# Dynamic 3x3 filtering, truncated Hartley mode mixing, and Gaussian blurring

A Trainium2 kernel in raw Bass, and a series of changes to it. Each change is traced through the code, then its result is given.

The sync queue loads eight images into the two-slot `x_ring`; TensorE projects their rows onto frequency and edge columns (`stage1`, PSUM banks 0 to 3), ScalarE copies these to `y_sb`, and `stage2` projects the other image axis into PSUM bank 4, which ScalarE copies to `data`. VectorE builds the per-image filter and combines it with `data` into `xht`, and GpSimd accumulates a batch blur of `xht` in `acc`. After all images, `odd_even` fills `mixin`, TensorE mixes channels with `w_sb`, and `to_modes`, `to_columns` and `to_rows` turn each mixed image back into pixels, which the sync queue stores from the two-slot `rows`. Loops run as a short prologue and `Fori` bodies over two slots. Every hand-over between engines is a semaphore count such as `s1_done`, `y_out`, `data_out` or `out_done`.

## The inputs

The reference program's inputs, by name, type and shape:

~~~text
x: float32 [8, 32, 128, 128]
L0_conv_conv_w: float32 [72, 32]
L0_conv_bn_gamma: float32 [72]
L0_conv_bn_beta: float32 [72]
L0_conv_bn_mean: float32 [72]
L0_conv_bn_var: float32 [72]
L0_conv_lamb_l: float32 [32]
L0_conv_lamb_h: float32 [32]
L0_conv_inside_all: float32 [32, 1, 1]
L1_conv_w1: float32 [32, 32, 20, 20]
~~~

## The kernel

This version passes the check below.

~~~python
from contextlib import ExitStack
import numpy as np
import concourse.bass as bass
from concourse import mybir
N, C, H = 8, 32, 128
MODES = 20
GROUPS, TAPS = 8, 9
J, Q, S = 4, 3, 2
SQ = S * Q
NP = SQ * 2 * J + 2 * J
NU = 2 * MODES + 4
NEDGE = 2 * (S * MODES + 1)
NDATA = SQ * NU + 2 * NEDGE
KT = TAPS + 1
KROWS = KT * J
PLANE = SQ * MODES
ND, NA, NB = 2 * PLANE, 3 * SQ * 8, 4 * PLANE
NTERM = 9
HALF = 33
NW = 2 * HALF
NF = 21 * 2
TRIPLES = 11
BPAD = 32
O_LT, O_RU, O_RE = 0, NP, NP + S * 2 * NU
O_BAS = O_RE + NEDGE
O_BT = O_BAS + 3 * PLANE
O_BC = O_BT + N * N
O_TW = O_BC + Q * C
O_LH = O_TW + NW
NC128 = O_LH + 3 * H
O_TAB = 0
O_MA = ND + NA + NB
O_MB, O_MC = O_MA + H, O_MA + 2 * H
O_PICK = O_MA + 3 * H
NC40 = O_PICK + GROUPS * TAPS
P_L, P_H, P_IN = 0, C, 2 * C
P_GAMMA = 3 * C
P_BETA, P_MEAN, P_VAR = P_GAMMA + GROUPS, P_GAMMA + 2 * GROUPS, P_GAMMA + 3 * GROUPS
NPAR = P_GAMMA + 4 * GROUPS
def frequency(s, j, q):
    a = min(Q * j + q, MODES // 2)
    return a if s == 0 else (MODES - a) % MODES
def column(s, b):
    return b if s == 0 else (MODES - b) % MODES
def blur_matrix(n):
    k = np.exp(-0.5 * np.arange(-4, 5, dtype=np.float32) ** 2)
    k = (k / k.sum()).astype(np.float64)
    m = np.zeros((n, n))
    for o in range(n):
        for i in range(9):
            m[o, min(max(o + i - 4, 0), n - 1)] += k[i]
    return m
def constants():
    th = 2 * np.pi / H
    h = np.arange(H)
    e1, e2 = np.zeros(H), np.zeros(H)
    e1[1], e1[H - 1] = 1, -1
    e2[H - 2], e2[0] = 1, -1
    lt = np.zeros((H, NP))
    ru = np.zeros((H, S, 2, NU))
    re = np.zeros((H, NEDGE))
    basis = np.zeros((3, S, Q, MODES))
    for s in range(S):
        for q in range(Q):
            for j in range(J):
                a = frequency(s, j, q)
                lt[:, ((s * Q + q) * 2) * J + j] = np.cos(th * a * h)
                lt[:, ((s * Q + q) * 2 + 1) * J + j] = np.sin(th * a * h)
        for b in range(MODES):
            bb = column(s, b)
            c, sn = np.cos(th * bb * h), np.sin(th * bb * h)
            ru[:, s, 0, b], ru[:, s, 0, MODES + b] = c, sn
            ru[:, s, 1, b], ru[:, s, 1, MODES + b] = -sn, c
            re[:, s * MODES + b], re[:, NEDGE // 2 + s * MODES + b] = c, sn
            basis[:, s, :, b] = np.array([1, np.cos(th * bb), np.sin(th * bb)])[:, None]
        ru[:, s, 0, 2 * MODES], ru[:, s, 0, 2 * MODES + 1] = e1, e2
        ru[:, s, 1, 2 * MODES + 2], ru[:, s, 1, 2 * MODES + 3] = e1, e2
    lt[:, NP - 2 * J:NP - J], lt[:, NP - J:] = e1[:, None], e2[:, None]
    re[:, NEDGE // 2 - 1], re[:, NEDGE - 1] = e1, e2
    d = np.zeros((KT, J, 2, S, Q, MODES))
    e = np.zeros((KT, J, 4, S, Q, MODES))
    f = np.zeros((KT, J, 3, S, Q, 8))
    for j in range(J):
        for s in range(S):
            for q in range(Q):
                a = frequency(s, j, q)
                ea = np.exp(1j * th * a)
                for b in range(MODES):
                    bb = column(s, b)
                    eb = np.exp(1j * th * bb)
                    g = 1 - 1j * np.conj(ea) * np.conj(eb)
                    for di in (-1, 0, 1):
                        for dj in (-1, 0, 1):
                            t = (di + 1) * 3 + dj + 1
                            k = g * ea ** di * eb ** dj
                            d[t, j, 0, s, q, b], d[t, j, 1, s, q, b] = k.real, k.imag
                            if di:
                                r = 0 if di < 0 else 2
                                z = g * (1 if di < 0 else ea) * eb ** dj
                                e[t, j, r, s, q, b], e[t, j, r + 1, s, q, b] = z.real, z.imag
                    if a == 0 and bb == 0:
                        d[TAPS, j, 0, s, q, b] = 1
                for di in (-1, 0, 1):
                    for dj in (-1, 1):
                        t, r = (di + 1) * 3 + dj + 1, (0 if dj < 0 else 1)
                        parts = [(r, ea ** di), (2 + r, -1j * ea ** di)]
                        if di:
                            parts.append((4 + (0 if di < 0 else 2) + r, 1 if di < 0 else ea))
                        for k, z in parts:
                            m = ([z, -1j * z * np.conj(ea), -z * np.conj(ea)] if dj < 0
                                 else [-1j * np.conj(ea) * z, z, 1j * z])
                            f[t, j, :, s, q, k] = np.real(m)
    table = np.concatenate([d.reshape(KROWS, ND), f.reshape(KROWS, NA), e.reshape(KROWS, NB)], 1)
    kept = np.concatenate([np.arange(HALF), np.arange(H - HALF, H)])
    tw = np.zeros((2, 2, BPAD, H))
    for b in range(MODES):
        tw[0, 0, b], tw[0, 1, b] = np.cos(th * h * b), -np.sin(th * h * (b + 1))
        tw[1, 0, b], tw[1, 1, b] = -np.sin(th * h * b), -np.cos(th * h * (b + 1))
    rows = blur_matrix(H)
    tw = (tw.reshape(128, H) @ rows.T)[:, kept] * (0.5 / (H * H))
    tw[:, HALF] = 0
    lh = np.zeros((3, 128, H))
    for s in range(3):
        for a in range(MODES + 1):
            lh[s, s * NF + 2 * a] = rows @ np.cos(th * h * a)
            lh[s, s * NF + 2 * a + 1] = rows @ np.sin(th * h * a)
    wide = np.zeros((128, NC128), np.float32)
    wide[:, O_LT:O_RU] = lt
    wide[:, O_RU:O_RE] = ru.reshape(H, -1)
    wide[:, O_RE:O_BAS] = re
    wide[:, O_BAS:O_BT] = basis.reshape(1, -1)
    wide[:, O_BT:O_BC] = blur_matrix(N).T.reshape(1, -1)
    wide[:Q * C, O_BC:O_TW] = np.kron(np.eye(Q), blur_matrix(C).T)
    wide[:, O_TW:O_LH] = tw
    wide[:, O_LH:] = lh.transpose(1, 0, 2).reshape(128, -1)
    t, own = np.arange(KROWS) // J, np.kron(np.arange(KROWS) % J, 1)[:, None] == (np.arange(128) // C)[None]
    narrow = np.zeros((KROWS, NC40), np.float32)
    narrow[:, O_TAB:O_MA] = table
    narrow[:, O_MA:O_MB] = own * (t < TAPS)[:, None]
    narrow[:, O_MB:O_MC] = own * (t == TAPS // 2)[:, None]
    narrow[:, O_MC:O_PICK] = -1.0 * own * (t == TAPS)[:, None]
    narrow[:, O_PICK:] = np.tile(t[:, None] == np.arange(TAPS)[None], (1, GROUPS))
    return wide, narrow
def hartley_conv_kernel(nc, x, wide, narrow, params, conv_wt, mix_w, out):
    fp32 = mybir.dt.float32
    ALU = mybir.AluOpType
    ACT = mybir.ActivationFunctionType
    AX = mybir.AxisListType
    HC = C // 2
    G1 = 8
    NG1 = C // G1
    def view(ap, *dims):
        return bass.AP(tensor=ap.tensor, offset=ap.offset, ap=[ap.ap[0], *[list(d) for d in dims]])
    def from_(n, least):
        return not isinstance(n, int) or n >= least
    ctx = ExitStack()
    with ctx:
        def sb(name, shape):
            return ctx.enter_context(nc.sbuf_tensor(name, shape, fp32))
        def sem(name):
            return ctx.enter_context(nc.semaphore(name))
        x_ring = sb("x_ring", [H, 2, C, H])
        k_wide = sb("k_wide", [128, NC128])
        k_narrow = sb("k_narrow", [KROWS, NC40])
        par = sb("par", [KROWS, NPAR])
        conv_sb = sb("conv_sb", [C, GROUPS * TAPS])
        w_sb = sb("w_sb", [128, S, Q * MODES, C])
        y_sb = sb("y_sb", [H, NP, C])
        data = sb("data", [128, 2, NDATA])
        pooled = sb("pooled", [C, 1])
        bn = sb("bn", [KROWS, 2, GROUPS])
        gain = sb("gain", [KROWS, 3, C])
        pick = sb("pick", [KROWS, GROUPS, TAPS])
        kb_mul = sb("kb_mul", [KROWS, 128])
        kb_add = sb("kb_add", [KROWS, 128])
        kb_tmp = sb("kb_tmp", [KROWS, 128])
        kb = sb("kb", [KROWS, 128])
        lf_all = sb("lf_all", [KROWS, GROUPS * TAPS])
        lf = sb("lf", [KROWS, GROUPS])
        lf_bn = sb("lf_bn", [KROWS, GROUPS])
        lf_tanh = sb("lf_tanh", [KROWS, GROUPS])
        prod_a = sb("prod_a", [128, 3 * SQ, 8])
        coef_a = sb("coef_a", [128, 3 * SQ])
        terms = sb("terms", [128, NTERM, PLANE])
        xht = sb("xht", [128, 2, PLANE])
        spread = sb("spread", [128, N, PLANE])
        acc = sb("acc", [128, N, PLANE])
        mixin = sb("mixin", [128, Q * MODES, J, 3, N])
        mixed = sb("mixed", [Q * C, N, S * J, BPAD])
        mixed_n = sb("mixed_n", [Q * C, 2, S * J, 4 * BPAD])
        modes = sb("modes", [128, 2, C + 1, NF])
        cols = sb("cols", [3 * NF, 2, TRIPLES, NW])
        rows = sb("rows", [H, 2, C, H])
        ps = ctx.enter_context(nc.psum_tensor("ps", [128, 8, 512], fp32))
        consts_in, params_in, narrow_in, rest_in, weights_in = map(
            sem, ("consts_in", "params_in", "narrow_in", "rest_in", "weights_in"))
        x_in = [sem(f"x_in{i}") for i in range(4)]
        s1_done, y_out, s2_done, pool_done, data_out = map(
            sem, ("s1_done", "y_out", "s2_done", "pool_done", "data_out"))
        setup, root_done, lf_done, k_step, bn_done, tanh_done, kb_done = map(
            sem, ("setup", "root_done", "lf_done", "k_step", "bn_done", "tanh_done", "kb_done"))
        coef_done, coef_used, f_step, xht_done, spread_done, acc_done = map(
            sem, ("coef_done", "coef_used", "f_step", "xht_done", "spread_done", "acc_done"))
        zeroed, eo_dve, eo_pool, mix_done, mixed_act, mixed_dve = map(
            sem, ("zeroed", "eo_dve", "eo_pool", "mix_done", "mixed_act", "mixed_dve"))
        pick_done, tr_done, modes_act, modes_dve, t_done, cols_act, cols_dve = map(
            sem, ("pick_done", "tr_done", "modes_act", "modes_dve", "t_done", "cols_act", "cols_dve"))
        f_done, rows_act, rows_dve = map(sem, ("f_done", "rows_act", "rows_dve"))
        out_done = [sem(f"out_done{i}") for i in range(2)]
        B_DATA, B_LF, B_COEF = 4, 5, 6
        B_TR, B_T, B_F = 3, 5, (7, 0, 1)
        K_LINKS, F_LINKS = 3, 3
        wide_row = k_wide[:, 0:1]
        def const(offset, *dims, rows_=128):
            return view(k_wide[0:rows_, offset:offset + 1], *dims)
        block = ctx.enter_context(nc.Block())
        CHUNKS = [(s, t, (6 if t == 0 else (5 if s < 2 else 4))) for s in range(3) for t in (0, 6)]
        @block.sync
        def _(sp):
            def load(n, u):
                for half in range(2):
                    if from_(n, 2):
                        sp.wait_ge(s1_done, (n - 2) * NG1 + (half + 1) * NG1 // 2)
                    sp.dma_start(x_ring[:, u, half * HC:(half + 1) * HC, :],
                                 x[n, half * HC:(half + 1) * HC, :, :].rearrange("c h w -> h c w")
                                 ).then_inc(x_in[2 * u + half], 16)
            sp.dma_start(k_wide[:, 0:O_BAS], wide[:, 0:O_BAS]).then_inc(consts_in, 16)
            load(0, 0)
            sp.dma_start(par[:, :], params).then_inc(params_in, 16)
            sp.dma_start(conv_sb[:, :], conv_wt).then_inc(params_in, 16)
            sp.dma_start(k_narrow[:, :], narrow).then_inc(narrow_in, 16)
            sp.dma_start(k_wide[:, O_BAS:], wide[:, O_BAS:]).then_inc(rest_in, 16)
            load(1, 1)
            for n in range(2, N):
                load(n, n % 2)
            sp.dma_start(w_sb[:, :, :, :], mix_w).then_inc(weights_in, 16)
            def store(n, u):
                sp.wait_ge(rows_act, n * 3 + 3)
                sp.wait_ge(rows_dve, n * 3 + 3)
                dst = out[bass.ds(n, 1), :, :, :] if not isinstance(n, int) else out[n:n + 1, :, :, :]
                sp.dma_start(dst.rearrange("a c h w -> h (a c) w"), rows[:, u, :, :]).then_inc(out_done[u], 16)
            with sp.Fori(0, N // 2) as it:
                for u in range(2):
                    store(it * 2 + u, u)
            for u in range(2):
                sp.wait_ge(out_done[u], 16 * (N // 2))
        @block.tensor
        def _(pe):
            def stage1(n, it, u):
                for g in range(NG1):
                    if g % 2 == 0:
                        pe.wait_ge(x_in[2 * u + g // 2], it * 16 + 16)
                    if from_(n, 1):
                        pe.wait_ge(y_out, (n - 1) * NG1 + g + 1)
                    for i in range(G1):
                        last = nc.tensor.matmul(ps[:, g, i * NP:(i + 1) * NP], x_ring[:, u, g * G1 + i, :],
                                                const(O_LT, (1, NP)), start=True, stop=True)
                    last.then_inc(s1_done, 1)
            def coefficients(m):
                pe.wait_ge(kb_done, m + 1)
                if from_(m, 1):
                    pe.wait_ge(coef_used, m)
                nc.tensor.matmul(ps[:, B_COEF, 0:ND + NA], kb[:, :], k_narrow[:, 0:ND + NA], start=True, stop=True)
                nc.tensor.matmul(ps[:, B_COEF + 1, 0:NB], kb[:, :], k_narrow[:, ND + NA:O_MA],
                                 start=True, stop=True).then_inc(coef_done, 1)
            def stage2(n):
                pe.wait_ge(y_out, (n + 1) * NG1)
                if from_(n, 1):
                    pe.wait_ge(data_out, n)
                for sq in range(SQ):
                    for cs in range(2):
                        nc.tensor.matmul(ps[:, B_DATA, sq * NU:(sq + 1) * NU],
                                         y_sb[:, (sq * 2 + cs) * J:(sq * 2 + cs + 1) * J, :],
                                         const(O_RU + ((sq // Q) * 2 + cs) * NU, (1, NU)),
                                         start=(cs == 0), stop=(cs == 1))
                for r in range(2):
                    at = SQ * NU + r * NEDGE
                    last = nc.tensor.matmul(ps[:, B_DATA, at:at + NEDGE],
                                            y_sb[:, NP - 2 * J + r * J:NP - J + r * J, :],
                                            const(O_RE, (1, NEDGE)), start=True, stop=True)
                last.then_inc(s2_done, 1)
            def filter_logits(n):
                if not from_(n, 1):
                    pe.wait_ge(params_in, 32)
                pe.wait_ge(pool_done, n + 1)
                if from_(n, 1):
                    pe.wait_ge(k_step, (n - 1) * K_LINKS + 1)
                nc.tensor.matmul(ps[0:KROWS, B_LF, 0:GROUPS * TAPS], view(pooled[:, 0:1], (0, KROWS)),
                                 conv_sb[:, :], start=True, stop=True).then_inc(lf_done, 1)
            def load_step(n, it, u):
                stage1(n, it, u)
                if from_(n, 1):
                    coefficients(n - 1)
                stage2(n)
                filter_logits(n)
            pe.wait_ge(consts_in, 16)
            for u in range(2):
                load_step(u, 0, u)
            with pe.Fori(1, N // 2) as it:
                for u in range(2):
                    load_step(it * 2 + u, it, u)
            coefficients(N - 1)
            pe.wait_ge(weights_in, 16)
            pe.wait_ge(rest_in, 16)
            pe.wait_ge(eo_dve, 1)
            pe.wait_ge(eo_pool, 3)
            for b in range(MODES):
                for q in range(Q):
                    at = (b % 8) * 2 * J * N
                    for s in range(S):
                        last = nc.tensor.matmul(
                            view(ps[q * C:(q + 1) * C, b // 8, at:at + 1], (1, 2 * J * N)),
                            w_sb[:, s, q * MODES + b, :],
                            mixin[:, q * MODES + b, :, 1 - s:3 - s, :], start=(s == 0), stop=(s == 1))
                if b % 8 == 7 or b == MODES - 1:
                    last.then_inc(mix_done, 1)
            def to_modes(n, u):
                pe.wait_ge(pick_done, n + 1)
                if from_(n, 1):
                    pe.wait_ge(modes_act, n)
                    pe.wait_ge(modes_dve, n)
                for sj in range(S * J):
                    last = nc.tensor.matmul(
                        view(ps[:, B_TR + sj // J, (sj % J) * Q * C:(sj % J) * Q * C + 1], (1, Q * C)),
                        mixed_n[:, u, sj, :],
                        const(O_BC, (1, Q * C), rows_=Q * C), start=True, stop=True)
                last.then_inc(tr_done, 1)
            def to_columns(n, u):
                pe.wait_ge(modes_act, n + 1)
                pe.wait_ge(modes_dve, n + 1)
                if from_(n, 1):
                    pe.wait_ge(cols_act, n)
                    pe.wait_ge(cols_dve, n)
                for t in range(TRIPLES):
                    last = nc.tensor.matmul(ps[0:3 * NF, B_T + t // 6, (t % 6) * NW:(t % 6 + 1) * NW],
                                            modes[:, u, 3 * t:3 * t + 3, :], const(O_TW, (1, NW)),
                                            start=True, stop=True)
                    if t in (5, TRIPLES - 1):
                        last.then_inc(t_done, 1)
            def to_rows(n, u):
                pe.wait_ge(cols_act, n + 1)
                pe.wait_ge(cols_dve, n + 1)
                for k, (s, t, nt) in enumerate(CHUNKS):
                    if k >= 3:
                        pe.wait_ge(rows_dve if k % 2 == 0 else rows_act, n * 3 + (k - 3) // 2 + 1)
                    elif from_(n, 1):
                        pe.wait_ge(rows_dve if k % 2 == 0 else rows_act, (n - 1) * 3 + (k + 3) // 2 + 1)
                    nc.tensor.matmul(ps[:, B_F[k % 3], 0:nt * NW],
                                     const(O_LH + s * H, (1, H), rows_=3 * NF), cols[:, u, t:t + nt, :],
                                     start=True, stop=True).then_inc(f_done, 1)
            pe.wait_ge(mixed_act, 1)
            pe.wait_ge(mixed_dve, 1)
            to_modes(0, 0)
            to_modes(1, 1)
            to_columns(0, 0)
            for n in (1, 2):
                to_modes(n + 1, (n + 1) % 2)
                to_columns(n, n % 2)
                to_rows(n - 1, (n - 1) % 2)
            with pe.Fori(1, 3) as it:
                for u in (1, 0):
                    n = it * 2 + (2 - u)
                    to_modes(n + 1, 1 - u)
                    to_columns(n, u)
                    to_rows(n - 1, 1 - u)
            to_columns(N - 1, 1)
            to_rows(N - 2, 0)
            to_rows(N - 1, 1)
        def place_modes(copy, quadrants, u, sem_done):
            for quad in quadrants:
                cs, v = quad // 2, quad % 2
                part = slice(32 * quad, 32 * quad + 32)
                copy(view(modes[part, u, 0, 2 * v + cs:2 * v + cs + 1], (2, MODES // 2 + 1), (NF, C)),
                     view(ps[part, B_TR, 0:1], (C, MODES // 2 + 1), (1, C)))
                top = 2 * (MODES - 1 + v) + cs
                last = copy(view(modes[part, u, 0, top:top + 1], (-2, MODES // 2 - 1), (NF, C)),
                            view(ps[part, B_TR + 1, C:C + 1], (C, MODES // 2 - 1), (1, C)))
            last.then_inc(sem_done, 1)
        def place_rows(copy, k, u):
            s, t, nt = CHUNKS[k]
            return copy(view(rows[:, u, 3 * t + s, 0:1], (3 * H, nt), (H - HALF, 2), (1, HALF)),
                        view(ps[:, B_F[k % 3], 0:1], (NW, nt), (HALF, 2), (1, HALF)))
        def unmix(copy, bank):
            b0, nb = bank * 8, min(8, MODES - bank * 8)
            copy(view(mixed[:, 0, 0, b0:b0 + 1], (BPAD, J), (S * J * BPAD, N), (1, nb)),
                 view(ps[0:Q * C, bank, 0:1], (2 * N, J), (1, N), (2 * J * N, nb)))
            skip = 0
            if bank == 0:
                skip = 1
                copy(view(mixed[:, 0, J, 0:1], (BPAD, J), (S * J * BPAD, N)),
                     view(ps[0:Q * C, 0, N:N + 1], (2 * N, J), (1, N)))
            first, at = MODES - b0 - skip, N + skip * 2 * J * N
            return copy(view(mixed[:, 0, J, first:first + 1], (BPAD, J), (S * J * BPAD, N), (-1, nb - skip)),
                        view(ps[0:Q * C, bank, at:at + 1], (2 * N, J), (1, N), (2 * J * N, nb - skip)))
        def odd_even(tt, j, e):
            part = slice(C * j, C * j + C)
            half = Q * MODES
            a = view(acc[part, 0, 0:1], (1, half), (PLANE, N))
            b = view(acc[part, 0, half:half + 1], (1, half), (PLANE, N))
            o = view(mixin[part, 0, j, e, 0:1], (J * 3 * N, half), (1, N))
            if e == 1:
                return tt(o, a, b, ALU.add)
            return tt(o, *((a, b) if e == 0 else (b, a)), ALU.subtract)
        @block.scalar
        def _(act):
            act.wait_ge(setup, 1)
            nc.scalar.activation(bn[:, 0, :], bn[:, 1, :], ACT.Sqrt).then_inc(root_done, 1)
            def load_step(n, it, u):
                for g in range(NG1):
                    act.wait_ge(s1_done, n * NG1 + g + 1)
                    nc.scalar.copy(view(y_sb[:, 0, g * G1:g * G1 + 1], (1, G1), (C, NP)),
                                   view(ps[:, g, 0:1], (NP, G1), (1, NP))).then_inc(y_out, 1)
                act.wait_ge(s2_done, n + 1)
                nc.scalar.mul(pooled[:, :], ps[0:C, B_DATA, 0:1], 1.0 / (H * H)).then_inc(pool_done, 1)
                nc.scalar.copy(data[:, u, :], ps[:, B_DATA, 0:NDATA]).then_inc(data_out, 1)
                act.wait_ge(bn_done, n + 1)
                nc.scalar.activation(lf_tanh[:, :], lf_bn[:, :], ACT.Tanh).then_inc(tanh_done, 1)
            for u in range(2):
                load_step(u, 0, u)
            with act.Fori(1, N // 2) as it:
                for u in range(2):
                    load_step(it * 2 + u, it, u)
            act.wait_ge(zeroed, 1)
            act.wait_ge(mix_done, 1)
            unmix(nc.scalar.copy, 0)
            act.wait_ge(mix_done, 3)
            unmix(nc.scalar.copy, 2).then_inc(mixed_act, 1)
            def modes_step(n, u):
                act.wait_ge(tr_done, n + 1)
                place_modes(nc.scalar.copy, (0, 1), u, modes_act)
            def cols_step(n, u):
                act.wait_ge(t_done, n * 2 + 1)
                nc.scalar.copy(cols[:, u, 0:6, :], ps[0:3 * NF, B_T, 0:6 * NW]).then_inc(cols_act, 1)
            def rows_step(n, u):
                for k in (0, 2, 4):
                    act.wait_ge(f_done, n * 6 + k + 1)
                    if k == 0 and from_(n, 2):
                        act.wait_ge(out_done[u], ((n - u) // 2 if isinstance(n, int) else 0) * 16)
                    place_rows(nc.scalar.copy, k, u).then_inc(rows_act, 1)
            act.wait_ge(zeroed, 2)
            modes_step(0, 0)
            modes_step(1, 1)
            cols_step(0, 0)
            for n in (1, 2):
                modes_step(n + 1, (n + 1) % 2)
                cols_step(n, n % 2)
                rows_step(n - 1, (n - 1) % 2)
            with act.Fori(1, 3) as it:
                for u in (1, 0):
                    n = it * 2 + (2 - u)
                    modes_step(n + 1, 1 - u)
                    cols_step(n, u)
                    act.wait_ge(out_done[1 - u], it * 16)
                    rows_step(n - 1, 1 - u)
            cols_step(N - 1, 1)
            rows_step(N - 2, 0)
            rows_step(N - 1, 1)
        @block.vector
        def _(dve):
            tt, tr = nc.vector.tensor_tensor, nc.vector.tensor_reduce
            dve.wait_ge(params_in, 32)
            dve.wait_ge(narrow_in, 16)
            par_g = [par[:, o:o + GROUPS] for o in (P_GAMMA, P_BETA, P_MEAN, P_VAR)]
            nc.vector.tensor_scalar(bn[:, 1, :], par_g[3], 1e-5, None, ALU.add).then_inc(setup, 1)
            nc.vector.scalar_tensor_tensor(gain[:, 0, :], par[:, P_IN:P_IN + C], 1.0, par[:, P_L:P_L + C],
                                           op0=ALU.add, op1=ALU.mult)
            tt(gain[:, 1, :], par[:, P_IN:P_IN + C], par[:, P_L:P_L + C], ALU.mult)
            nc.vector.tensor_scalar(gain[:, 2, :], par[:, P_H:P_H + C], 1.0, None, ALU.add).then_inc(setup, 1)
            dve.wait_ge(root_done, 1)
            nc.vector.reciprocal(lf[:, :], bn[:, 0, :]).then_inc(setup, 1)
            dve.wait_ge(setup, 3)
            def gains(i):
                return view(gain[:, i, 0:1], (0, J), (1, C))
            tt(bn[:, 0, :], par_g[0], lf[:, :], ALU.mult).then_inc(setup, 1)
            tt(view(kb_mul[:, 0:1], (C, J), (1, C)), gains(0),
               view(k_narrow[:, O_MA:O_MA + 1], (C, J), (1, C)), ALU.mult)
            tt(view(kb_add[:, 0:1], (C, J), (1, C)), gains(1),
               view(k_narrow[:, O_MC:O_MC + 1], (C, J), (1, C)), ALU.mult)
            tt(view(kb_tmp[:, 0:1], (C, J), (1, C)), gains(2),
               view(k_narrow[:, O_MB:O_MB + 1], (C, J), (1, C)), ALU.mult).then_inc(setup, 1)
            dve.wait_ge(setup, 5)
            tt(kb_add[:, :], kb_add[:, :], kb_tmp[:, :], ALU.add)
            tt(pick[:, :, :], view(bn[:, 0, 0:1], (1, GROUPS), (0, TAPS)),
               view(k_narrow[:, O_PICK:O_PICK + 1], (TAPS, GROUPS), (1, TAPS)), ALU.mult)
            tt(lf_bn[:, :], par_g[2], bn[:, 0, :], ALU.mult).then_inc(setup, 1)
            dve.wait_ge(setup, 6)
            tt(bn[:, 1, :], par_g[1], lf_bn[:, :], ALU.subtract).then_inc(setup, 1)
            dve.wait_ge(setup, 7)
            def taps(n):
                base = n * K_LINKS
                dve.wait_ge(lf_done, n + 1)
                tt(lf_all[:, :], ps[0:KROWS, B_LF, 0:GROUPS * TAPS],
                   view(pick[:, 0, 0:1], (1, GROUPS * TAPS)), ALU.mult).then_inc(k_step, 1)
                dve.wait_ge(k_step, base + 1)
                tr(lf[:, :], view(lf_all[:, 0:1], (TAPS, GROUPS), (1, TAPS)), AX.X, ALU.add).then_inc(k_step, 1)
                dve.wait_ge(k_step, base + 2)
                tt(lf_bn[:, :], lf[:, :], bn[:, 1, :], ALU.add).then_inc(bn_done, 1)
                dve.wait_ge(tanh_done, n + 1)
                tt(view(kb_tmp[:, 0:1], (C, J), (J, GROUPS), (1, C // GROUPS)),
                   view(lf_tanh[:, 0:1], (0, J), (1, GROUPS), (0, C // GROUPS)),
                   view(kb_mul[:, 0:1], (C, J), (J, GROUPS), (1, C // GROUPS)), ALU.mult).then_inc(k_step, 1)
                dve.wait_ge(k_step, base + 3)
                tt(kb[:, :], kb_tmp[:, :], kb_add[:, :], ALU.add).then_inc(kb_done, 1)
            def combine(m, u):
                base = m * F_LINKS
                entry = lambda at, *dims: view(data[:, u, at:at + 1], *dims)
                low = lambda at, *dims: view(ps[:, B_COEF, at:at + 1], *dims)
                edge = SQ * NU
                dve.wait_ge(coef_done, m + 1)
                dve.wait_ge(data_out, m + 1)
                tt(view(prod_a[:, 0, 0:1], (8 * SQ, 3), (8, SQ), (1, 4)), entry(2 * MODES, (0, 3), (NU, SQ), (1, 4)),
                   low(ND, (8 * SQ, 3), (8, SQ), (1, 4)), ALU.mult)
                tt(view(prod_a[:, 0, 4:5], (8, 3 * SQ), (1, 4)),
                   entry(edge + NEDGE // 2 - 1, (0, 3 * SQ), (NEDGE // 2, 4)),
                   low(ND + 4, (8, 3 * SQ), (1, 4)), ALU.mult).then_inc(f_step, 1)
                tt(view(terms[:, 0, 0:1], (MODES, SQ), (PLANE, 2), (1, MODES)),
                   entry(0, (NU, SQ), (MODES, 2), (1, MODES)),
                   low(0, (MODES, SQ), (PLANE, 2), (1, MODES)), ALU.mult)
                for s in range(S):
                    at = s * Q * MODES
                    last = tt(view(terms[:, 2, at:at + 1], (PLANE, 4), (MODES, Q), (1, MODES)),
                              entry(edge + s * MODES, (NEDGE // 2, 4), (0, Q), (1, MODES)),
                              view(ps[:, B_COEF + 1, at:at + 1], (PLANE, 4), (MODES, Q), (1, MODES)), ALU.mult)
                last.then_inc(coef_used, 1)
                dve.wait_ge(f_step, base + 1)
                tr(coef_a[:, :], prod_a[:, :, :], AX.X, ALU.add).then_inc(f_step, 1)
                dve.wait_ge(f_step, base + 2)
                tt(view(terms[:, 6, 0:1], (MODES, 3 * SQ), (1, MODES)), view(coef_a[:, 0:1], (1, 3 * SQ), (0, MODES)),
                   const(O_BAS, (MODES, 3 * SQ), (1, MODES)), ALU.mult).then_inc(f_step, 1)
                dve.wait_ge(f_step, base + 3)
                if from_(m, 2):
                    dve.wait_ge(acc_done, m - 1)
                tr(xht[:, u, :], view(terms[:, 0, 0:1], (1, PLANE), (PLANE, NTERM)), AX.X, ALU.add).then_inc(xht_done, 1)
            def load_step(n, it, u):
                if from_(n, 1):
                    combine(n - 1, 1 - u)
                taps(n)
            dve.wait_ge(rest_in, 16)
            for u in range(2):
                load_step(u, 0, u)
            with dve.Fori(1, N // 2) as it:
                for u in range(2):
                    load_step(it * 2 + u, it, u)
            combine(N - 1, 1)
            dve.wait_ge(acc_done, N)
            dve.wait_ge(zeroed, 1)
            for j in (0, 1, 2):
                for e in range(3):
                    last = odd_even(tt, j, e)
            last.then_inc(eo_dve, 1)
            dve.wait_ge(mix_done, 2)
            unmix(nc.vector.tensor_copy, 1).then_inc(mixed_dve, 1)
            def modes_step(n, u):
                dve.wait_ge(tr_done, n + 1)
                place_modes(nc.vector.tensor_copy, (2, 3), u, modes_dve)
            def cols_step(n, u):
                dve.wait_ge(t_done, n * 2 + 2)
                nc.vector.tensor_copy(cols[:, u, 6:TRIPLES, :],
                                      ps[0:3 * NF, B_T + 1, 0:(TRIPLES - 6) * NW]).then_inc(cols_dve, 1)
            def rows_step(n, u):
                for k in (1, 3, 5):
                    dve.wait_ge(f_done, n * 6 + k + 1)
                    place_rows(nc.vector.tensor_copy, k, u).then_inc(rows_dve, 1)
            dve.wait_ge(zeroed, 2)
            modes_step(0, 0)
            modes_step(1, 1)
            cols_step(0, 0)
            for n in (1, 2):
                modes_step(n + 1, (n + 1) % 2)
                cols_step(n, n % 2)
                rows_step(n - 1, (n - 1) % 2)
            with dve.Fori(1, 3) as it:
                for u in (1, 0):
                    n = it * 2 + (2 - u)
                    modes_step(n + 1, 1 - u)
                    cols_step(n, u)
                    dve.wait_ge(out_done[1 - u], it * 16)
                    rows_step(n - 1, 1 - u)
            cols_step(N - 1, 1)
            for n in (N - 2, N - 1):
                dve.wait_ge(out_done[n % 2], (n // 2) * 16)
                rows_step(n, n % 2)
        @block.gpsimd
        def _(pool):
            tt = nc.gpsimd.tensor_tensor
            nc.gpsimd.memset(mixin[:, :, :, :, :], 0.0)
            nc.gpsimd.memset(mixed[:, :, :, :], 0.0).then_inc(zeroed, 1)
            nc.gpsimd.memset(modes[:, :, :, :], 0.0)
            nc.gpsimd.memset(rows[:, :, :, :], 0.0).then_inc(zeroed, 1)
            pool.wait_ge(rest_in, 16)
            def spread_step(n, u):
                pool.wait_ge(xht_done, n + 1)
                src = view(xht[:, u, 0:1], (0, N), (1, PLANE))
                if isinstance(n, int):
                    at = k_wide[:, O_BT + n * N:O_BT + n * N + 1]
                else:
                    at = k_wide[:, bass.ds(n * N + O_BT, 1)]
                weight = view(at, (1, N), (0, PLANE))
                if not from_(n, 1):
                    tt(acc[:, :, :], src, weight, ALU.mult).then_inc(acc_done, 1)
                    return
                pool.wait_ge(acc_done, n)
                tt(spread[:, :, :], src, weight, ALU.mult).then_inc(spread_done, 1)
                pool.wait_ge(spread_done, n)
                tt(acc[:, :, :], acc[:, :, :], spread[:, :, :], ALU.add).then_inc(acc_done, 1)
            for u in range(2):
                spread_step(u, u)
            with pool.Fori(1, N // 2) as it:
                for u in range(2):
                    spread_step(it * 2 + u, u)
            pool.wait_ge(acc_done, N)
            pool.wait_ge(zeroed, 2)
            for e in range(3):
                odd_even(tt, 3, e).then_inc(eo_pool, 1)
            pool.wait_ge(eo_pool, 3)
            def pick_step(n, u):
                if from_(n, 2):
                    pool.wait_ge(tr_done, n - 1)
                src = mixed[:, n, :, :] if isinstance(n, int) else mixed[:, bass.ds(n, 1), :, :]
                nc.gpsimd.tensor_copy(view(mixed_n[:, u, 0, 0:1], (4 * BPAD, S * J), (BPAD, 4), (1, BPAD)),
                                      view(src, (BPAD, S * J), (0, 4), (1, BPAD))).then_inc(pick_done, 1)
            pool.wait_ge(mixed_act, 1)
            pool.wait_ge(mixed_dve, 1)
            for u in range(2):
                pick_step(u, u)
            with pool.Fori(1, N // 2) as it:
                for u in range(2):
                    pick_step(it * 2 + u, u)
def kernel(**inputs):
    import concourse.bacc as bacc
    from concourse.bass_utils import run_bass_kernel_spmd
    wide, narrow = constants()
    w1 = np.asarray(inputs["L1_conv_w1"])
    a_at = np.array([[[frequency(s, j, q) for q in range(Q)] for s in range(S)] for j in range(J)])
    b_at = np.array([[column(s, b) for b in range(MODES)] for s in range(S)])
    mix_w = w1[:, :, a_at[:, :, :, None], b_at[None, :, None, :]]
    mix_w = np.ascontiguousarray(mix_w.transpose(2, 0, 3, 4, 5, 1)).reshape(J * C, S, Q * MODES, C)
    def per_channel(a):
        return np.broadcast_to(np.asarray(a).reshape(1, C), (KROWS, C))
    def per_tap(a):
        a = np.asarray(a).reshape(GROUPS, TAPS).T
        return np.repeat(np.concatenate([a, a[:1]], 0), J, axis=0)
    params = np.concatenate(
        [per_channel(inputs[f"L0_conv_{k}"]) for k in ("lamb_l", "lamb_h", "inside_all")]
        + [per_tap(inputs[f"L0_conv_bn_{k}"]) for k in ("gamma", "beta", "mean", "var")], 1)
    arrays = {
        "x": np.ascontiguousarray(inputs["x"]),
        "wide": wide,
        "narrow": narrow,
        "params": np.ascontiguousarray(params),
        "conv_wt": np.ascontiguousarray(np.asarray(inputs["L0_conv_conv_w"]).T),
        "mix_w": mix_w,
    }
    nc = bacc.Bacc("TRN2", target_bir_lowering=False, num_devices=1)
    args = [nc.dram_tensor(k, a.shape, mybir.dt.from_np(a.dtype), kind="ExternalInput").ap()
            for k, a in arrays.items()]
    out = nc.dram_tensor("out", (N, C, H, H), mybir.dt.float32, kind="ExternalOutput").ap()
    hartley_conv_kernel(nc, *args, out)
    result = run_bass_kernel_spmd(nc, [arrays], core_ids=[0])
    return result.results[0]["out"]
~~~

## The check

Each version is built for the chip and then run in the instruction-level simulator with its race detector on. The run must end, and the outputs must be finite and agree with the reference within bounds. A version can fail by a data race (a PSUM bank conflict among them), a semaphore race, a deadlock, NaN or inf, wrong values, a read of memory that it has not written, or a refusal by the build. The simulator fills memory that was never written with NaN and refuses most reads of bytes that still belong to an earlier tile.

## Change 1, to the kernel above

~~~diff
--- before.py
+++ after.py
@@ -221,9 +221,10 @@
                 for half in range(2):
                     if from_(n, 2):
                         sp.wait_ge(s1_done, (n - 2) * NG1 + (half + 1) * NG1 // 2)
+                    src = x[bass.ds(n, 1), half * HC:(half + 1) * HC, :, :] if not isinstance(n, int) else \
+                        x[n:n + 1, half * HC:(half + 1) * HC, :, :]
                     sp.dma_start(x_ring[:, u, half * HC:(half + 1) * HC, :],
-                                 x[n, half * HC:(half + 1) * HC, :, :].rearrange("c h w -> h c w")
-                                 ).then_inc(x_in[2 * u + half], 16)
+                                 src.rearrange("a c h w -> h (a c) w")).then_inc(x_in[2 * u + half], 16)
             sp.dma_start(k_wide[:, 0:O_BAS], wide[:, 0:O_BAS]).then_inc(consts_in, 16)
             load(0, 0)
             sp.dma_start(par[:, :], params).then_inc(params_in, 16)
~~~

The load of `x` now takes the image by a length-one slice, written for both integer and runtime indices, and folds that axis into the channels with `"a c h w -> h (a c) w"`. Two things are to be checked: whether the grouping `(a c)` is legal when the slice holds only `HC` of the `C` channels, and whether source and `x_ring` destination still agree in shape and channel order.

Every call of `load` here passes a Python integer: `load(0, 0)`, `load(1, 1)` and `for n in range(2, N)`. The branch taken is therefore `x[n:n + 1, half * HC:(half + 1) * HC, :, :]`, of shape 1, 16, 128, 128. A step of `a` in `x` is 32 * 128 * 128 = 524288 elements and a step of `c` is 16384. Sixteen channels span only 262144, so the two steps would not chain if `a` had two positions. It has one, so its step is never taken, and `(a c)` is 16 positions with the single step 16384.

The view has axes 128, 16, 128 in the order h, c, w. `x_ring[:, u, half * HC:(half + 1) * HC, :]` is 128 partitions by 16 by 128, so each channel lands at its own number on that axis, where `x_ring[:, u, g * G1 + i, :]` reads channel `g * G1 + i`. Each half is still one DMA that adds 16 to `x_in[2 * u + half]`, which is what `it * 16 + 16` counts, and the `s1_done` wait still stands before it.

Verdict: it passes the check.

Result: the version passed the check.

## Change 2, to the kernel above

This one passes the check and is taken as given; a later change starts from it.

~~~diff
--- before.py
+++ after.py
@@ -217,6 +217,7 @@
         CHUNKS = [(s, t, (6 if t == 0 else (5 if s < 2 else 4))) for s in range(3) for t in (0, 6)]
         @block.sync
         def _(sp):
+            pairs = x.rearrange("n (k s) (p r) w -> n (s p) k (r w)", s=2, r=2)
             def load(n, u):
                 for half in range(2):
                     if from_(n, 2):
~~~

## Change 3, on top of change 2

~~~diff
--- before.py
+++ after.py
@@ -21,7 +21,8 @@
 NF = 21 * 2
 TRIPLES = 11
 BPAD = 32
-O_LT, O_RU, O_RE = 0, NP, NP + S * 2 * NU
+O_LT, O_RU = 0, 4 * NP
+O_RE = O_RU + S * 2 * NU
 O_BAS = O_RE + NEDGE
 O_BT = O_BAS + 3 * PLANE
 O_BC = O_BT + N * N
@@ -125,7 +126,10 @@
             lh[s, s * NF + 2 * a] = rows @ np.cos(th * h * a)
             lh[s, s * NF + 2 * a + 1] = rows @ np.sin(th * h * a)
     wide = np.zeros((128, NC128), np.float32)
-    wide[:, O_LT:O_RU] = lt
+    pair = np.zeros((2, H // 2, 2, 2, NP))
+    for i in range(2):
+        pair[i, :, :, i] = lt.reshape(H // 2, 2, NP)
+    wide[:, O_LT:O_RU] = pair.reshape(H, 4 * NP)
     wide[:, O_RU:O_RE] = ru.reshape(H, -1)
     wide[:, O_RE:O_BAS] = re
     wide[:, O_BAS:O_BT] = basis.reshape(1, -1)
@@ -159,7 +163,7 @@
             return ctx.enter_context(nc.sbuf_tensor(name, shape, fp32))
         def sem(name):
             return ctx.enter_context(nc.semaphore(name))
-        x_ring = sb("x_ring", [H, 2, C, H])
+        x_ring = sb("x_ring", [H, 2, C // 2, 2 * H])
         k_wide = sb("k_wide", [128, NC128])
         k_narrow = sb("k_narrow", [KROWS, NC40])
         par = sb("par", [KROWS, NPAR])
@@ -222,8 +226,8 @@
                 for half in range(2):
                     if from_(n, 2):
                         sp.wait_ge(s1_done, (n - 2) * NG1 + (half + 1) * NG1 // 2)
-                    sp.dma_start(x_ring[:, u, half * HC:(half + 1) * HC, :],
-                                 x[n, half * HC:(half + 1) * HC, :, :].rearrange("c h w -> h c w")
+                    sp.dma_start(x_ring[:, u, half * HC // 2:(half + 1) * HC // 2, :],
+                                 pairs[n, :, half * HC // 2:(half + 1) * HC // 2, :]
                                  ).then_inc(x_in[2 * u + half], 16)
             sp.dma_start(k_wide[:, 0:O_BAS], wide[:, 0:O_BAS]).then_inc(consts_in, 16)
             load(0, 0)
@@ -253,9 +257,12 @@
                         pe.wait_ge(x_in[2 * u + g // 2], it * 16 + 16)
                     if from_(n, 1):
                         pe.wait_ge(y_out, (n - 1) * NG1 + g + 1)
-                    for i in range(G1):
-                        last = nc.tensor.matmul(ps[:, g, i * NP:(i + 1) * NP], x_ring[:, u, g * G1 + i, :],
-                                                const(O_LT, (1, NP)), start=True, stop=True)
+                    for i in range(G1 // 2):
+                        for r in range(2):
+                            last = nc.tensor.matmul(ps[:, g, 2 * i * NP:2 * (i + 1) * NP],
+                                                    x_ring[:, u, g * G1 // 2 + i, r * H:(r + 1) * H],
+                                                    const(O_LT + r * 2 * NP, (1, 2 * NP)),
+                                                    start=(r == 0), stop=(r == 1))
                     last.then_inc(s1_done, 1)
             def coefficients(m):
                 pe.wait_ge(kb_done, m + 1)
~~~

Images now load through `pairs`, two channels to a partition span and two rows to a line, and `stage1` accumulates two matmuls per channel pair against a widened `O_LT` table. Two things are to be checked: whether the zero blocks and row order of `pair` match the layout in `x_ring`, and whether each pair's accumulation in `ps[:, g]` survives the other pairs' `start` flags.

In `pairs` a channel is `2k + s` and a row `2p + r`. A step of `p` is 256 elements and 64 of them make 16384, the step of `s`, so partition `64s + p` is one stride; `(r w)` is 256 contiguous elements. `x_ring[:, u, k, r * H:(r + 1) * H]` then holds row `2p + r` of channel `2k + s`. On row `64i + p`, `pair` holds `lt[2p + r]` at column `r * 112 + i * 56` and zeros in the other 56-column block. Each matmul puts channel `2k` in its first 56 output columns and `2k + 1` in the next 56, the order in which ScalarE's `(NP, G1), (1, NP)` reads bank `g`.

The loop issues `r = 0` with `start` and `r = 1` without it before the next pair begins. The Trainium skill, "PSUM — Partial Sum Buffer", states that an opening matmul clears the written bits of its whole bank, on the 32-partition quadrants it writes (here all 128 partitions), and leaves the data. The second matmul finds its 112 columns written and adds. The next pair's clear reaches the bits of earlier pairs after their sums are finished and leaves their data, and four pairs fill 448 of 512 columns.

Verdict: it passes the check.

Result: the version passed the check.

## Change 4, on top of change 1

~~~diff
--- before.py
+++ after.py
@@ -7,7 +7,7 @@
 GROUPS, TAPS = 8, 9
 J, Q, S = 4, 3, 2
 SQ = S * Q
-NP = SQ * 2 * J + 2 * J
+NP = SQ * 2 * J + 2
 NU = 2 * MODES + 4
 NEDGE = 2 * (S * MODES + 1)
 NDATA = SQ * NU + 2 * NEDGE
@@ -581,6 +581,15 @@
             for n in (N - 2, N - 1):
                 dve.wait_ge(out_done[n % 2], (n // 2) * 16)
                 rows_step(n, n % 2)
+        def odd_even(tt, j, e):
+            part = slice(C * j, C * j + C)
+            half = Q * MODES
+            a = view(acc[part, 0, 0:1], (1, half), (PLANE, N))
+            b = view(acc[part, 0, half:half + 1], (1, half), (PLANE, N))
+            o = view(mixin[part, 0, j, e, 0:1], (J * 3 * N, half), (1, N))
+            if e == 1:
+                return tt(o, a, b, ALU.add)
+            return tt(o, *((a, b) if e == 0 else (b, a)), ALU.subtract)
         @block.gpsimd
         def _(pool):
             tt = nc.gpsimd.tensor_tensor
~~~

`NP` shrinks from `SQ * 2 * J + 2 * J` to `SQ * 2 * J + 2`, and an `odd_even` with the printed body is defined again before the gpsimd block. Two things are to be checked: whether the edge columns of `lt`, counted back from `NP`, stay apart from the frequency columns `stage2` reads in `y_sb`, and whether both callers of `odd_even` get the intended function.

`NP` is now 6 * 2 * 4 + 2 = 50. The frequency columns of `lt` sit at `((s * Q + q) * 2) * J + j` and the same plus `J`, so they fill columns 0 to 47, the last block, `sq` = 5, holding cosines in 40 to 43 and sines in 44 to 47. The edge assignment, made after that loop, writes `lt[:, NP - 2 * J:NP - J]`, columns 42 to 45, with `e1` and `lt[:, NP - J:]`, columns 46 to 49, with `e2`. Two of the four cosines and all four sines of block 5 are overwritten.

`stage2` reads `y_sb[:, (sq * 2 + cs) * J:(sq * 2 + cs + 1) * J, :]`, which for `sq` = 5 is 40 to 43 and 44 to 47. It therefore mixes differences of two image rows in place of sums over 128 rows. The edge reads, 42 to 45 and 46 to 49, are still right.

The repeated `odd_even` has the same body in the same scope, so both callers get the intended function. Twenty of the 120 `PLANE` columns of `xht` are finite but wrong for every image, and the output does not match the reference.

Verdict: it gives wrong values.

Result: the version gave wrong values.

~~~text
output 0 (8, 32, 128, 128): relative error 2.038e-01 (under 2e-2 is asked for); farthest at (0, 24, 86, 0): -0.00029560085386037827 for -0.0004619804967660457
~~~
